# A change to a kernel

A Trainium2 kernel in raw Bass. Each change is traced through the code before it is run; then its result is given, and at the end why.

## The inputs

The reference program's inputs, by name, type and shape:

~~~text
L0_attn_x: float32 [4, 256, 256]
L0_attn_norm1_w: float32 [256]
L0_attn_left_W: float32 [256, 256]
L0_attn_left_b: float32 [256]
L0_attn_right_W: float32 [256, 256]
L0_attn_right_b: float32 [256]
L0_attn_conv_w: float32 [4, 256]
L0_attn_conv_b: float32 [256]
L0_attn_ga_W: float32 [256, 256]
L0_attn_ga_b: float32 [256]
L0_attn_gx_W: float32 [256, 256]
L0_attn_gx_b: float32 [256]
L0_attn_a_param: float32 [256]
L0_attn_out_W: float32 [256, 256]
L0_attn_out_b: float32 [256]
L0_attn_norm2_w: float32 [256]
L0_attn_up1_W: float32 [256, 768]
L0_attn_up1_b: float32 [768]
L0_attn_up2_W: float32 [256, 768]
L0_attn_up2_b: float32 [768]
L0_attn_down_W: float32 [768, 256]
L0_attn_down_b: float32 [256]
L0_ffn_gate_w: float32 [256, 8]
L0_ffn_w1: float32 [8, 256, 1024]
L0_ffn_b1: float32 [8, 1024]
L0_ffn_w2: float32 [8, 1024, 256]
L0_ffn_b2: float32 [8, 256]
L0_c: float32 [4, 256]
L0_wmod: float32 [256, 1536]
~~~

## The kernel

This version passes the check below. Parts that the changes do not touch are left out, as marked.

~~~python
from contextlib import ExitStack
import concourse.bass as bass
from concourse import mybir
ALU = mybir.AluOpType
ACT = mybir.ActivationFunctionType
F32 = mybir.dt.float32
F32R = mybir.dt.float32r
I32 = mybir.dt.int32
BF16 = mybir.dt.bfloat16
P = 128
HT = 512
CAP = 320
class Order:
    def __init__(self):
        self.filled, self.drained, self.at, self.next = [0] * 8, [0] * 8, {}, 0
    def take(self, key, drains=1, bank=None):
        b = self.next if bank is None else bank
        self.next = (b + 1) % 8
        self.filled[b] += 1
        self.at[key] = (b, self.filled[b], self.drained[b])
        self.drained[b] += drains
    def loop(self, key, bank):
        self.at[key] = (bank, self.filled[bank], self.drained[bank])
class Steps:
    def __init__(self, engine, sem):
        self.engine, self.sem, self.n = engine, sem, 0
    def mark(self, ins):
        ins.then_inc(self.sem, 1)
        self.n += 1
        return self.n
    def need(self, n):
        self.engine.wait_ge(self.sem, n)
    def link(self, ins):
        self.need(self.mark(ins))
def adaln_block(nc, I, out):
    B, S, D = I["L0_attn_x"].shape
    H = I["L0_attn_left_W"].shape[1]
    F = I["L0_attn_up1_W"].shape[1]
    _, E = I["L0_ffn_gate_w"].shape
    FE = I["L0_ffn_w1"].shape[2]
    T = B * S
    NH = T // HT
    TT = T // P
    TH = HT // P
    BH = HT // S
    KD, KH, KF, KE = D // P, H // P, F // P, FE // P
    TAPS = I["L0_attn_conv_w"].shape[0]
    PAD = TAPS - 1
# ... lines 49 to 57 left out
    order = Order()
    for key in ["cT", "mod_a", ("xh", 0, 0), ("xh", 0, 1), ("ms", 0), "vec", ("rb", 0), ("xh", 1, 0), ("xh", 1, 1)]:
        order.take(key, drains=2 if key[0] in ("xh", "rb") else 1)
# ... lines 61 to 71 left out
    def take_out(hf):
        for dt in range(KD):
            order.take(("out", hf, dt))
# ... lines 75 to 88 stand in the diff
    def take_down(hf):
# ... lines 90 to 118 left out
    take_up(1, 1)
    take_up(1, 2)
# ... lines 121 to 133 stand in the diff
    order.take(("busy", 1), drains=0)
    take_xh2(1)
    order.take(("logits", 1), drains=2)
# ... lines 137 to 145 left out
    with ctx:
        sem = lambda n: ctx.enter_context(nc.semaphore(n))
        bank = [ctx.enter_context(nc.psum_tensor(f"bank{b}", [P, HT], F32)) for b in range(8)]
        filled = [sem(f"bank_filled{b}") for b in range(8)]
        drained = [sem(f"bank_drained{b}") for b in range(8)]
        SA, CA, GA, SB, CB, GB = range(6)
        top = [(nc.sbuf_base + 31) // 32 * 32]
        def at(name, off, shape, dt=F32):
            return nc.alloc_sbuf_tensor_at(name, [P, *shape], dt, offset=off)
        def region(size):
            off = top[0]
            top[0] += (size + 31) // 32 * 32
            return off
        def new(name, shape, dt=F32):
            n = 4
            for s in shape:
                n *= s
            return at(name, region(n), shape, dt)
        ident = new("ident", [P])
        rows = new("rows", [P])
        rows_e = new("rows_e", [P])
        cols = new("cols", [NV])
        b1c = new("b1c", [E * KE])
        b1_now = new("b1_now", [KE])
        mod = new("mod", [2 * 5, B])
        gbb = new("gbb", [B, D])
        small = new("small", [64])
        c_row = new("c_row", [D])
        cT = new("cT", [KD, B])
# ... lines 175 to 182 left out
        before = new("before", [E, E])
        earlier, all_ones = new("earlier", [P], BF16), new("all_ones", [P], BF16)
# ... lines 185 to 194 stand in the diff
        o_xT = top[0]
        xT = new("xT", [KD, T])
# ... lines 197 to 204 left out
        raw_a = new("raw_a", [len(first), KD, D])
# ... lines 206 to 214 left out
        x_tok, x2_tok = at("x_tok", o_x, [TT, D]), at("x2_tok", o_x, [TT, D])
        o_r1 = region(2 * KF * T * 4)
        TB = KD * T * 4
# ... lines 218 to 228 left out
        wmod = at("wmod", o_r1 + 4 * TB, [KD, GB * D])
# ... lines 230 to 237 stand in the diff
        e1_hi, e1_lo = at("e1_hi", o_wm, [KD, FE], F32R), at("e1_lo", o_wm + EB, [KD, FE], F32R)
# ... lines 239 to 242 left out
        biases = at("biases", o_r1, [TT, D])
# ... lines 244 to 250 stand in the diff
            w1_hi.append(at(f"w1_hi{s}", o, [KD, FE], F32R))
            w1_lo.append(at(f"w1_lo{s}", o + EB, [KD, FE], F32R))
        for s, o in enumerate((o_n, o_wm + 2 * EB)):
# ... lines 254 to 266 stand in the diff
        xe_hi = [at(f"xe_hi{s}", o_c + 2 * s * CB4, [KD, CAP], F32R) for s in range(2)]
        xe_lo = [at(f"xe_lo{s}", o_c + (4 + 2 * s) * CB4, [KD, CAP], F32R) for s in range(2)]
        xe_tok = [at(f"xe_tok{s}", o_c + 8 * CB4 + s * ST * D * 4, [ST, D]) for s in range(2)]
        assert 12 * CB4 + 2 * ST * D * 4 <= 12 * HB and 2 * ST * D * 4 <= 4 * BH * (S + PAD) * 4
        y_tok = [at(f"y_tok{s}", o_rbuf + s * ST * D * 4, [ST, D]) for s in range(2)]
# ... lines 272 to 285 stand in the diff
        vec_in, c_in, ffn_in = sem("vec_in"), sem("c_in"), sem("ffn_in")
        wmod_in, wmod2_in, wmod3_in, vec2_in = sem("wmod_in"), sem("wmod2_in"), sem("wmod3_in"), sem("vec2_in")
        a_in = [sem(f"a_in_{n}") for n, _ in first]
        m_in = [sem(f"m_in_{n}") for n in second]
        wm_hi_done, wm_lo_done = sem("wm_hi_done"), sem("wm_lo_done")
        par_in, softplus_done = sem("par_in"), sem("softplus_done")
# ... lines 292 to 297 left out
        conv_done = sem("conv_done")
# ... lines 299 to 302 left out
        h2_hi, h2_lo = sem("h2_hi"), sem("h2_lo")
# ... lines 304 to 318 stand in the diff
        e2_hi_done, e2_lo_done = sem("e2_hi_done"), sem("e2_lo_done")
        eg_hi_done, eg_lo_done = sem("eg_hi_done"), sem("eg_lo_done")
        stored = sem("stored")
# ... lines 322 to 333 stand in the diff
            return engine.value_load(overflow[0:1, 0:1], min_val=0, max_val=1)
        def load_vectors(engine, some, done):
# ... lines 336 to 341 left out
        def _(sp):
# ... lines 343 to 361 left out
            def load_w1(e):
                sp.dma_start(e_raw1[:].rearrange("p (e k n) -> p e k n", e=1, k=KD), w1v[:, bass.ds(e, 1)]).then_inc(raw1_in, 16)
            def load_w2(e):
                sp.dma_start(e_raw2[:].rearrange("p (e k n) -> p e k n", e=1, k=KE), w2v[:, bass.ds(e, 1)]).then_inc(raw2_in, 16)
# ... lines 366 to 374 stand in the diff
            with sp.If(ov == 0):
                def rows_of(buf, e, room):
# ... lines 377 to 398 stand in the diff
                        sp.wait_ge(filled[b5], turned + e + 2)
                        load_x(e + 3)
                        sp.wait_ge(w1_lo_done, e + 3)
                        load_w1(e + 3)
# ... lines 403 to 414 stand in the diff
                    sp.wait_ge(b_scattered[hf], 16 * TH)
# ... lines 416 to 431 left out
        def _(pe):
            def begin(key):
                b, _, need = order.at[key]
                if need:
                    pe.wait_ge(drained[b], need)
                return b, bank[b]
            def end(ins, b):
                ins.then_inc(filled[b], 1)
            def until_drained(key, times=1):
                b, _, before_ = order.at[key]
                pe.wait_ge(drained[b], before_ + times)
            def transposes(key, src, n, rows_, step=P):
                b, ps = begin(key)
                for j in range(n):
                    ins = nc.tensor.transpose(ps[:, j * step:j * step + rows_], src(j), ident[0:rows_, 0:rows_])
                end(ins, b)
# ... lines 448 to 514 left out
            def stay_busy(key, w, n):
                b, ps = begin(key)
                for k in range(n):
                    ins = nc.tensor.matmul(ps[:], w[:, 0:P], w[:, 0:HT], start=True, stop=True)
                end(ins, b)
# ... lines 520 to 541 left out
            side("right", 0, 1)
# ... lines 543 to 564 stand in the diff
                pe.wait_ge(n_lo_done, KD * (hf + 1))
                product(("up1", hf, m), wm(0, KD)(m), split_of(n_hi, n_lo, hf), KD)
                product(("up2", hf, m), wm(1, KD)(m), split_of(n_hi, n_lo, hf), KD)
            def down(hf, dts=range(KD)):
                wm_ready(3)
                pe.wait_ge(v_hi_done, KF * (hf + 1))
                pe.wait_ge(v_lo_done, KF * (hf + 1))
                for dt in dts:
                    product(("down", hf, dt), wm(2, KF)(dt), split_of(v_hi, v_lo, hf), KF)
# ... lines 574 to 597 left out
            def places(hf):
                pe.wait_ge(consts2_done, 3)
                pe.wait_ge(sel_done, hf + 1)
                sel = sel_16
# ... lines 602 to 605 left out
                for t in range(t0 + TH - 1):
                    a = max(t + 1 - t0, 0)
                    n = TH + 1 - a
                    ins = nc.tensor.matmul(ps[:, a * E:(a + n) * E].rearrange("p (t e) -> p t e", e=E), all_ones[:],
# ... lines 610 to 616 stand in the diff
                end(ins, b)
            def second_biases(hf):
                until_drained(("cwT", hf))
# ... lines 620 to 638 left out
            up(1, 1)
            up(1, 2)
# ... lines 641 to 653 stand in the diff
            pe.wait_ge(w1_hi_done, 1)
            stay_busy(("busy", 1), w1_hi[0].rearrange("p k n -> p (k n)"), 6)
# ... lines 656 to 662 left out
            def all_experts():
                pe.wait_ge(h2_hi, NH * KD)
                pe.wait_ge(h2_lo, NH * KD)
                with pe.Fori(0, E) as e:
                    pe.wait_ge(e1_hi_done, e + 1)
                    pe.wait_ge(e1_lo_done, e + 1)
                    for n in range(NH * KE):
                        hf, f = n // KE, n % KE
                        b, _, need = order.at[("s1", n % 4)]
# ... lines 672 to 723 left out
            with pe.If(ov == 0):
                for j in range(2):
                    b, _, need = order.at[("rest", j)]
# ... lines 727 to 740 left out
        def _(act):
            def full(key):
                b, n, _ = order.at[key]
                act.wait_ge(filled[b], n)
                return b, bank[b]
            def until_drained(key, times=1):
                b, _, before_ = order.at[key]
# ... lines 748 to 760 stand in the diff
            def ln_root(n):
                hf = (n - 1) % NH
# ... lines 763 to 769 left out
            def mean_root(key, hf):
                b, ps = full(key)
                nc.scalar.activation(rms[:, hf, :], ps[:, 0:TH], ACT.Sqrt, bias=eps_rms, scale=1.0 / D).then_inc(drained[b], 1)
            def hi_of_n(hf, key):
                for dt in range(KD):
# ... lines 775 to 780 stand in the diff
            act.dma_start(b2_row[0:E, :], I["L0_ffn_b2"]).then_inc(ffn_in, 16)
# ... lines 782 to 831 left out
            for m in range(KH):
# ... lines 833 to 840 stand in the diff
                until_drained(("up2", n // KF, n % KF))
                nc.scalar.activation(v_hi[:, n % KF, hs[n // KF]], v_tile[n % 4], ACT.Copy).then_inc(v_hi_done, 1)
# ... lines 843 to 849 left out
            def keep_x2(hf):
                for p in range(2):
                    until_drained(("x2t", hf, p))
                    b, ps = full(("x2t", hf, p))
                    nc.scalar.activation(x2_tok[:, hf * TH + 2 * p:hf * TH + 2 * p + 2, :], ps[:].rearrange("p (q d) -> p q d", q=2),
                                         ACT.Copy).then_inc(drained[b], 1)
# ... lines 856 to 862 stand in the diff
                nc.scalar.activation(rt[:, 1, ts, :], rt[:, 0, ts, :], ACT.Exp).then_inc(exp_done, 1)
# ... lines 864 to 966 left out
        def _(dve):
            st = Steps(dve, dve_step)
            def full(key):
                b, n, _ = order.at[key]
                dve.wait_ge(filled[b], n)
                return b, bank[b]
            def until_drained(key, times=1):
                b, _, before_ = order.at[key]
                dve.wait_ge(drained[b], before_ + times)
            hs = [slice(h * HT, (h + 1) * HT) for h in range(NH)]
            nc.vector.memset(small[:, 0:1], 1.0).then_inc(consts_done, 1)
            nc.vector.memset(small[:, 1:2], 1e-5)
# ... lines 979 to 985 stand in the diff
# ... lines 986 to 991 left out
            def ln_apply(tile, dst, n, empties=None, first=0):
# ... lines 993 to 999 left out
# ... lines 1000 to 1009 stand in the diff
            ln_stats(x_tiles(0))
# ... lines 1011 to 1016 stand in the diff
                st.link(nc.vector.reciprocal(lru[:, 2, :], lru[:, 2, :]))
                st.link(nc.vector.tensor_tensor(lru[:, 2, :], lru[:, 2, :], lru[:, 1, :], ALU.mult))
# ... lines 1019 to 1050 left out
            def rms_apply(key, hf, src, w):
# ... lines 1052 to 1054 left out
                for dt in range(KD):
                    ins = nc.vector.scalar_tensor_tensor(out=xn[:, dt, hs[hf]], in0=hT[:, dt, hs[hf]], scalar=C(w, dt), in1=ps[:],
# ... lines 1057 to 1059 left out
            def rms_lo(key, hf, n):
                b, _, _ = order.at[key]
                for dt in range(KD):
                    dve.wait_ge(n_hi_done, KD * (n - 1) + dt + 1)
                    ins = nc.vector.tensor_tensor(n_lo[:, dt, hs[hf]], xn[:, dt, hs[hf]], n_hi[:, dt, hs[hf]].bitcast(F32), ALU.subtract)
# ... lines 1065 to 1073 left out
            def conv(n):
                hf, m = n // KH, n % KH
                until_drained(("right", hf, m), 2)
                for k in range(PAD):
                    ins = nc.vector.scalar_tensor_tensor(
# ... lines 1079 to 1096 left out
            def bounded(g, s1, s2):
                st.mark(nc.vector.tensor_scalar(s1, g, 0.0, 2.0, ALU.is_ge, ALU.mult))
                st.link(nc.vector.tensor_scalar(s2, g, -1.0, None, ALU.mult))
# ... lines 1100 to 1108 stand in the diff
                for k in range(hf * KH, (hf + 1) * KH):
                    until_drained(("gate", hf, k % KH, 1))
# ... lines 1111 to 1131 left out
            b, ps = full("mod_b")
# ... lines 1133 to 1138 stand in the diff
            st.need(inputs(1))
# ... lines 1140 to 1143 left out
            recur(2)
# ... lines 1145 to 1155 stand in the diff
                b, ps = full(("up2", hf, m))
                if n >= 4:
                    dve.wait_ge(v_lo_done, n - 3)
                nc.vector.scalar_tensor_tensor(out=v_tile[n % 4], in0=ps[:], scalar=C("up2_b", m), in1=g_tile[n % 4],
                                               op0=ALU.add, op1=ALU.mult).then_inc(drained[b], 1)
            def x2_of(hf):
                for dt in range(KD):
# ... lines 1163 to 1166 left out
                    for q in range(BH):
                        bb = hf * BH + q
                        xs = xT[:, dt, bb * S:(bb + 1) * S]
                        ins = nc.vector.scalar_tensor_tensor(out=xs, in0=tmp[:, 2 + dt, q * S:(q + 1) * S], scalar=M(GA, dt, bb), in1=xs,
# ... lines 1171 to 1191 left out
            big, high, both = small[:, 24:24 + TT], small[:, 40:40 + TT], small[:, 48:48 + TT]
            def across(v):
                return v.rearrange("p (t e) -> p t e", e=1).to_broadcast([P, TH, E])
            def choose(hf):
                ts = slice(hf * TH, (hf + 1) * TH)
# ... lines 1197 to 1210 left out
                sel = rt[:, 6, ts, :]
                nc.vector.tensor_scalar(sel_16[:, ts, :], rank, 2.0, None, ALU.is_lt).then_inc(sel_done, 1)
                st.link(nc.vector.tensor_scalar(sel, rank, 2.0, None, ALU.is_lt))
# ... lines 1214 to 1219 stand in the diff
                b, ps = full(("places", hf))
# ... lines 1221 to 1224 left out
                slot, sel = rt[:, 7, ts, :], rt[:, 6, ts, :]
# ... lines 1226 to 1228 left out
                until_drained(("places", hf))
                st.link(nc.vector.tensor_tensor(slot, slot, sel, ALU.mult))
                st.mark(nc.vector.tensor_reduce(high[:, ts], slot, mybir.AxisListType.X, ALU.max))
# ... lines 1232 to 1252 stand in the diff
                                        ALU.subtract).then_inc(w1_lo_done, 1)
# ... lines 1254 to 1257 left out
            for n in range(KF + 1):
# ... lines 1259 to 1263 left out
                if n == 3:
                    rms_apply(("rb2", 1), 1, ("out", 1), "norm2_w")
# ... lines 1266 to 1288 stand in the diff
            until_drained(("xr", 1, 0))
            until_drained(("xr", 1, 1))
# ... lines 1291 to 1297 left out
            for hf in range(NH):
                for k in range(2):
                    p = 2 * hf + k
# ... lines 1301 to 1323 stand in the diff
                        dve.wait_ge(xe_hi_done, e * KD + dt + 1)
                        nc.vector.tensor_tensor(xe_lo[e % 2][:, dt, :], bank[b][:, 0:CAP], xe_hi[e % 2][:, dt, :].bitcast(F32), ALU.subtract).then_inc(xe_lo_done, 1)
                def own_lo_of(e, f):
                    dve.wait_ge(own_hi_done, e * KE + f + 1)
                    nc.vector.tensor_tensor(own_lo[e % 2][:, f, :], own_raw[:, f % 4, :], own_hi[e % 2][:, f, :].bitcast(F32), ALU.subtract).then_inc(own_lo_done, 1)
# ... lines 1329 to 1338 stand in the diff
                    if e + 1 < E:
# ... lines 1340 to 1348 left out
                    if e + 1 < E:
# ... lines 1350 to 1361 stand in the diff
                for hf in range(NH):
# ... lines 1363 to 1365 left out
                with dve.Fori(0, E) as e:
# ... lines 1367 to 1372 left out
                    for t8 in range(TT):
                        b, base, before_ = order.at[("rest", t8 % 4)]
# ... lines 1375 to 1384 left out
        def _(pool):
# ... lines 1386 to 1394 left out
            nc.gpsimd.affine_select(out=earlier[:], in_=earlier[:], compare_op=ALU.is_gt, fill=0.0, base=0,
                                    pattern=[[1, P]], channel_multiplier=-1).then_inc(consts2_done, 1)
            nc.gpsimd.memset(before[:], 1.0).then_inc(pool_step, 1)
# ... lines 1398 to 1403 stand in the diff
            def lo(dst, whole, hi, done):
                nc.gpsimd.tensor_tensor(dst, whole, hi.bitcast(F32), ALU.subtract).then_inc(done, 1)
            for n in range(NH * KF):
                hf, m = n // KF, n % KF
# ... lines 1408 to 1419 stand in the diff
                pool.wait_ge(slots_done, 2 * hf + 2)
# ... lines 1421 to 1438 stand in the diff
                with pool.Fori(0, E) as e:
                    pool.wait_ge(e1_hi_done, e + 1)
                    lo(e1_lo[:], e_raw1[:].rearrange("p (k n) -> p k n", k=KD), e1_hi[:], e1_lo_done)
# ... lines 1442 to 1447 stand in the diff
    from concourse.bass_utils import run_bass_kernel_spmd
    nc = bacc.Bacc("TRN2", target_bir_lowering=False, num_devices=1)
    arrays, aps = {}, {}
    for name, a in inputs.items():
# ... lines 1452 to 1457 stand in the diff
~~~

## The check

Each version is built for the chip and then run in the instruction-level simulator with its race detector on. The run must end, and the outputs must be finite and agree with the reference within bounds. A version can fail by a data race, a semaphore race, a deadlock, NaN or inf, wrong values, a read of memory that it has not written, or a refusal by the build. The simulator fills memory that was never written with NaN and refuses most reads of bytes that still belong to an earlier tile.

## Change 1, to the kernel above

~~~diff
--- before.py
+++ after.py
@@ -75,14 +75,12 @@
     take_gates(0)
     take_side("right", 1)
     take_side("left", 1)
-    order.take("mod_b")
+    for key in ["mod_b", "gb", "b1"]:
+        order.take(key)
     take_gates(1)
-    order.take(("busy", 3), drains=0)
     take_out(0)
     order.take(("ms2", 0))
     order.take(("rb2", 0), drains=2)
-    for key in [("gb", 0), ("gb", 1), "b1"]:
-        order.take(key)
     def take_up(hf, m):
         order.take(("up1", hf, m))
         order.take(("up2", hf, m))
@@ -121,13 +119,13 @@
     take_x2t(0)
     take_up(1, 3)
     take_up(1, 4)
+    take_up(1, 5)
     take_xh2(0)
-    take_up(1, 5)
+    order.take(("down", 1, 0))
     order.take(("logits", 0), drains=2)
     take_h2t(0)
-    order.take(("down", 1, 0))
+    order.take(("down", 1, 1))
     order.take(("places", 0))
-    order.take(("down", 1, 1))
     order.take(("cwT", 0))
     take_x2t(1)
     take_biases(0)
@@ -185,10 +183,10 @@
         sel_16 = new("sel_16", [TT, E], BF16)
         slot_base = new("slot_base", [E])
         overflow = new("overflow", [1], I32)
-        unused_slots = new("unused_slots", [E])
         slot_a, slot_b = new("slot_a", [TT], I32), new("slot_b", [TT], I32)
-        row_a, row_b = new("row_a", [TT], I32), new("row_b", [TT], I32)
-        w_a, w_b = new("w_a", [TT]), new("w_b", [TT])
+        EXTRA = E + 2
+        DX = D + EXTRA
+        blank = new("blank", [(CAP + P - 1) // P, EXTRA])
         lru = new("lru", [8, KH])
         a_col = new("a_col", [KH])
         rt = new("rt", [9, TT, E])
@@ -230,8 +228,8 @@
         wmod_gb = at("wmod_gb", o_xT, [KD, D])
         bound_tmp = at("bound_tmp", o_t + 10 * HB, [2, D])
         xhat = at("xhat", o_t + 6 * HB, [TT, D])
-        o_rbuf = top[0]
-        rbuf = new("rbuf", [4, BH, S + PAD])
+        o_rbuf = region(max(4 * BH * (S + PAD), TT * DX) * 4)
+        rbuf = at("rbuf", o_rbuf, [4, BH, S + PAD])
         e_raw1 = at("e_raw1", o_raw, [EPACK])
         e_raw2 = at("e_raw2", o_raw + EB, [EPACK])
         assert 4 * EB <= 6 * NM * 4 and 2 * EB <= 3 * NM * 4
@@ -244,7 +242,7 @@
         g_hi = at("g_hi", o_r1, [KE, T], F32R)
         g_lo = at("g_lo", o_r1 + KE * T * 4, [KE, T], F32R)
         g_raw = at("g_raw", o_r1 + 2 * KE * T * 4, [4, HT])
-        acc = at("acc", o_rbuf, [TT, D])
+        acc = at("acc", o_xT, [TT, D])
         assert 2 * KE * T * 4 + 4 * HB <= 2 * KF * T * 4 + 12 * HB
         w1_hi, w1_lo, w2_hi, w2_lo = [], [], [], []
         for s, o in enumerate((o_wa, o_wm)):
@@ -254,13 +252,15 @@
             w2_hi.append(at(f"w2_hi{s}", o, [KE, D], F32R))
             w2_lo.append(at(f"w2_lo{s}", o + EB, [KE, D], F32R))
         assert 2 * EB <= 2 * NA * 4 and 4 * EB <= 6 * NM * 4 and 2 * EB <= 2 * TB
-        h2_tok = at("h2_tok", o_xT, [2, NH, 2, D])
+        h2_rows = at("h2_rows", o_rbuf, [TT, DX])
         CB4 = CAP * 4
         own_hi = [at(f"own_hi{s}", o_r1 + 2 * s * KE * CB4, [KE, CAP], F32R) for s in range(2)]
         own_lo = [at(f"own_lo{s}", o_r1 + (2 * s + 1) * KE * CB4, [KE, CAP], F32R) for s in range(2)]
-        y_a, y_b = at("y_a", o_r1 + 4 * KE * CB4, [TT, D]), at("y_b", o_xT + TB, [TT, D])
-        assert 4 * KE * CB4 + TT * D * 4 <= 2 * KF * T * 4
         ST = (CAP + P - 1) // P
+        o_g = o_r1 + 4 * KE * CB4
+        gb_rows = [at(f"gb_rows{s}", o_g + s * ST * D * 4, [ST, D]) for s in range(2)]
+        meta = at("meta", o_g + 2 * ST * D * 4, [E, ST, EXTRA])
+        assert 4 * KE * CB4 + 2 * ST * D * 4 + E * ST * EXTRA * 4 <= 2 * KF * T * 4
         LAST = CAP - (ST - 1) * P
         own_raw = at("own_raw", o_t, [4, CAP])
         o_c = o_t + 4 * CB4
@@ -272,14 +272,13 @@
         assert top[0] <= nc.sbuf_usable_end, (top[0], nc.sbuf_usable_end)
         ones = small[:, 0:1]
         eps_ln, eps_rms = small[:, 1:2], small[:, 2:3]
-        def h2_tile(t):
-            return h2_tok[:, t // 2 % 2, t // TH, t % 2, :]
         def C(name, k=0):
             return cols[:, row[name] + k:row[name] + k + 1]
         def M(which, dt, b):
             return mod[:, 2 * which + dt, b:b + 1]
         x_view = I["L0_attn_x"].rearrange("b s d -> (b s) d").rearrange("(t p) d -> p t d", p=P)
-        out_view = out.rearrange("b s d -> (b s) d").rearrange("(t p) d -> p t d", p=P)
+        out_rows = out.rearrange("b s d -> (b s) d")
+        out_view = out_rows[0:T].rearrange("(t p) d -> p t d", p=P)
         def packed(w):
             return w.rearrange("(k p) n -> p k n", p=P)
         x_in = [sem(f"x_in{h}") for h in range(NH)]
@@ -304,15 +303,16 @@
         top_done, exp_done = sem("top_done"), sem("exp_done")
         consts2_done, sel_done = sem("consts2_done"), sem("sel_done")
         overflow_done, slots_done = sem("overflow_done"), sem("slots_done")
-        rest_done, rows_done = sem("rest_done"), sem("rows_done")
+        rest_done = sem("rest_done")
+        marks_done, blank_done, blank_in = sem("marks_done"), sem("blank_done"), sem("blank_in")
+        table_in, base_in, spare_in = sem("table_in"), sem("base_in"), sem("spare_in")
+        meta_in, gb_in = [sem(f"meta_in{e}") for e in range(E)], [sem(f"gb_in{s}") for s in range(2)]
         rows_filled = sem("rows_filled")
         a_scattered, b_scattered = [sem(f"a_scattered{h}") for h in range(NH)], [sem(f"b_scattered{h}") for h in range(NH)]
         xe_in = [sem(f"xe_in{s}") for s in range(2)]
         xe_hi_done, xe_lo_done = sem("xe_hi_done"), sem("xe_lo_done")
         own_hi_done, own_lo_done = sem("own_hi_done"), sem("own_lo_done")
-        y_out = [sem(f"y_out{s}") for s in range(2)]
-        a_gathered = [sem(f"a_gathered{t}") for t in range(TT)]
-        b_gathered = [sem(f"b_gathered{t}") for t in range(TT)]
+        y_added = [sem(f"y_added{s}") for s in range(2)]
         w1_hi_done, w1_lo_done, w2_hi_done, w2_lo_done = sem("w1_hi_done"), sem("w1_lo_done"), sem("w2_hi_done"), sem("w2_lo_done")
         raw1_in, raw2_in = sem("raw1_in"), sem("raw2_in")
         e1_hi_done, e1_lo_done = sem("e1_hi_done"), sem("e1_lo_done")
@@ -322,12 +322,12 @@
         dve_step, pool_step = sem("dve_step"), sem("pool_step")
         acc_done = sem("acc_done")
         g_free, acc_turn = sem("g_free"), sem("acc_turn")
-        bias_done = sem("bias_done")
+        bias_done, gb_bounded, gbb_in = sem("bias_done"), sem("gb_bounded"), sem("gbb_in")
         abs_done, x2_half = sem("abs_done"), sem("x2_half")
         def three(m, n):
             return ((m[0], n[0]), (m[0], n[1]), (m[1], n[0]))
-        x_rows = nc.dram_tensor("x_rows", (E * T, D), F32, kind="Internal").ap()
-        y_rows = nc.dram_tensor("y_rows", (E * CAP, D), F32, kind="Internal").ap()
+        x_rows = nc.dram_tensor("x_rows", (E * T, DX), F32, kind="Internal").ap()
+        gb_table = nc.dram_tensor("gb_table", (B, D), F32, kind="Internal").ap()
         whole = (ST - 1) * P
         def overflowed(engine):
             engine.wait_ge(overflow_done, 1)
@@ -366,9 +366,22 @@
             load_w1(0)
             load_w2(0)
             xr = I["L0_attn_x"].rearrange("b s d -> (b s) d")
-            sp.dma_start(x_rows.rearrange("(e c) d -> e c d", c=T)[:, 0:CAP],
+            by_expert = x_rows.rearrange("(e c) d -> e c d", c=T)
+            sp.dma_start(by_expert[:, 0:CAP, 0:D],
                          xr[0:CAP].rearrange("(e c) d -> e c d", e=1).to_broadcast([E, CAP, D])).then_inc(rows_filled, 16)
+            sp.dma_start(out_rows[T:T + CAP], xr[0:CAP]).then_inc(spare_in, 16)
+            sp.wait_ge(blank_done, 2)
+            for k in range(ST):
+                n = P if k < ST - 1 else LAST
+                sp.dma_start(by_expert[:, k * P:k * P + n, D:DX].rearrange("e p d -> p e d"),
+                             blank[0:n, k:k + 1, :].to_broadcast([n, E, EXTRA])).then_inc(blank_in, 16)
             sp.wait_ge(rows_filled, 16)
+            sp.wait_ge(blank_in, 16 * ST)
+            sp.wait_ge(gb_bounded, 1)
+            sp.dma_start(gb_table, c_row[0:B, :]).then_inc(table_in, 16)
+            sp.wait_ge(table_in, 16)
+            sp.dma_start(gbb[:].rearrange("p b d -> p (b d)"),
+                         gb_table.rearrange("(o b) d -> o (b d)", o=1).to_broadcast([P, B * D])).then_inc(gbb_in, 16)
             sp.wait_ge(w1_lo_done, 1)
             load_w1(1)
             ov = overflowed(sp)
@@ -377,22 +390,20 @@
                     r = buf[e * room:e * room + CAP]
                     return r[0:whole].rearrange("(k p) d -> p k d", p=P), r[whole:CAP].rearrange("(c o) d -> c o d", o=1)
                 def load_x(e):
-                    a, b = rows_of(x_rows, e, T)
+                    a, b = rows_of(x_rows[:, 0:D], e, T)
                     sp.dma_start(xe_tok[e % 2][:, 0:ST - 1, :], a).then_inc(xe_in[e % 2], 16)
                     sp.dma_start(xe_tok[e % 2][0:LAST, ST - 1:ST, :], b).then_inc(xe_in[e % 2], 16)
-                def store_y(e):
-                    for j, per in ((2, 2), (3, 1)):
-                        b, _, before_ = order.at[("rest", j)]
-                        sp.wait_ge(drained[b], before_ + (e + 1) * per)
-                    a, b = rows_of(y_rows, e, CAP)
-                    sp.dma_start(a, y_tok[e % 2][:, 0:ST - 1, :]).then_inc(y_out[e % 2], 16)
-                    sp.dma_start(b, y_tok[e % 2][0:LAST, ST - 1:ST, :]).then_inc(y_out[e % 2], 16)
+                    a, b = rows_of(x_rows[:, D:DX], e, T)
+                    sp.dma_start(meta[:, e, 0:ST - 1, :], a).then_inc(meta_in[e], 16)
+                    sp.dma_start(meta[0:LAST, e, ST - 1:ST, :], b).then_inc(meta_in[e], 16)
                 for hf in range(NH):
                     sp.wait_ge(a_scattered[hf], 16 * TH)
                 load_x(0)
                 for hf in range(NH):
                     sp.wait_ge(b_scattered[hf], 16 * TH)
                 load_x(1)
+                sp.wait_ge(rest_done, TT // 2)
+                sp.dma_start(out_view, x2_tok[:]).then_inc(base_in, 16)
                 b5, turned, _ = order.at[("rest", 1)]
                 for e in range(-1, E):
                     if e + 3 < E:
@@ -403,12 +414,8 @@
                     if e + 2 < E:
                         sp.wait_ge(w2_lo_done, e + 2)
                         load_w2(e + 2)
-                    if e >= 0:
-                        store_y(e)
-                for p in range(TT // 2):
-                    sp.wait_ge(acc_done, 2 * (p + 1))
-                    sp.dma_start(out_view[:, 2 * p:2 * p + 2, :], y_b[:, 2 * p:2 * p + 2, :]).then_inc(stored, 16)
-                sp.wait_ge(stored, 16 * (TT // 2))
+                for s in range(2):
+                    sp.wait_ge(y_added[s], 16 * ST * (E // 2))
             with sp.Else():
                 for hf in range(NH):
                     sp.wait_ge(a_scattered[hf], 16 * TH)
@@ -543,22 +550,18 @@
             side("left", 1, 1)
             pe.wait_ge(wmod2_in, 16)
             modulation("mod_b", range(2 * GA, 2 * GB))
+            pe.wait_ge(wmod3_in, 16)
+            b, ps = begin("gb")
+            for k in range(KD):
+                ins = nc.tensor.matmul(ps[0:B, 0:D], cT[:, k, :], wmod_gb[:, k, :], start=(k == 0), stop=(k == KD - 1))
+            end(ins, b)
+            pe.wait_ge(ffn_in, 16 * 3)
+            transposes("b1", lambda j: rows_e[0:E * KE, :], 1, E * KE)
             gates(1)
             pe.wait_ge(a_in[4], 16)
-            stay_busy(("busy", 3), raw_a[:, 0].rearrange("p k n -> p (k n)"), 3)
             out_products(0)
             mean_square2(0)
             spread2(0)
-            pe.wait_ge(wmod3_in, 16)
-            for g in range(2):
-                b, ps = begin(("gb", g))
-                for bb in range(2):
-                    for k in range(KD):
-                        ins = nc.tensor.matmul(ps[:, bb * D:(bb + 1) * D], cT[:, k, 2 * g + bb:2 * g + bb + 1].to_broadcast([P, P]),
-                                               wmod_gb[:, k, :], start=(k == 0), stop=(k == KD - 1))
-                end(ins, b)
-            pe.wait_ge(ffn_in, 16 * 3)
-            transposes("b1", lambda j: rows_e[0:E * KE, :], 1, E * KE)
             wm_ready(2)
             def up(hf, m):
                 pe.wait_ge(n_hi_done, KD * (hf + 1))
@@ -610,7 +613,7 @@
                                            sel[:, t:t + 1, :].to_broadcast([P, n, E]), start=False, stop=(t == t0 + TH - 2))
                 end(ins, b)
             def turn_weights(hf):
-                pe.wait_ge(top_done, hf + 1)
+                pe.wait_ge(top_done, 2 * hf + 2)
                 b, ps = begin(("cwT", hf))
                 for j in range(TH):
                     ins = nc.tensor.transpose(ps[0:E, j * P:(j + 1) * P], rt[:, 5, hf * TH + j, :], ident[:])
@@ -641,13 +644,13 @@
             x2_to_tokens(0)
             up(1, 3)
             up(1, 4)
+            up(1, 5)
             xhat2_blocks(0)
-            up(1, 5)
+            down(1, [0])
             logits(0)
             to_tokens("h2t", 0, hT)
-            down(1, [0])
+            down(1, [1])
             places(0)
-            down(1, [1])
             turn_weights(0)
             x2_to_tokens(1)
             second_biases(0)
@@ -748,13 +751,12 @@
                 act.wait_ge(drained[b], before_ + times)
             hs = [slice(h * HT, (h + 1) * HT) for h in range(NH)]
             act.dma_start(c_row[0:B, :], I["L0_c"]).then_inc(c_in, 16)
-            act.dma_start(a_col[:].rearrange("p (k o) -> p k o", o=1), I["L0_attn_a_param"].rearrange("(k p o) -> p k o", p=P, o=1), allow_slow_non_contiguous=True).then_inc(par_in, 16)
             act.dma_start(wmod[:, :, 0:2 * D], packed(I["L0_wmod"])[:, :, 0:2 * D]).then_inc(wmod_in, 16)
+            act.dma_start(a_col[:].rearrange("p (k o) -> p k o", o=1), I["L0_attn_a_param"].rearrange("(k p o) -> p k o", p=P, o=1),
+                          allow_slow_non_contiguous=True).then_inc(par_in, 16)
             act.wait_ge(consts_done, 2)
             act.wait_ge(c_in, 16)
             nc.scalar.activation(c_sig[0:B, :], c_row[0:B, :], ACT.Sigmoid).then_inc(sigmoid_done, 1)
-            act.wait_ge(abs_done, 1)
-            nc.scalar.activation(lru[:, 1, :], lru[:, 1, :], ACT.Sigmoid).then_inc(abs_done, 1)
             def m_hi(n):
                 act.wait_ge(m_in[n], 16)
                 nc.scalar.activation(wm_hi[:, n], raw_m[:, n], ACT.Copy).then_inc(wm_hi_done, 1)
@@ -775,6 +777,8 @@
                     until_drained(key, dt + 1)
                     nc.scalar.activation(n_hi[:, dt, hs[hf]], xn[:, dt, hs[hf]], ACT.Copy).then_inc(n_hi_done, 1)
             ln_root(1)
+            act.wait_ge(abs_done, 1)
+            nc.scalar.activation(lru[:, 1, :], lru[:, 1, :], ACT.Sigmoid).then_inc(abs_done, 1)
             load_vectors(act, names[0::2], vec_in)
             act.dma_start(rows_e[0:E * KE, :], I["L0_ffn_b1"].rearrange("e (k p) -> (e k) p", p=P)).then_inc(ffn_in, 16)
             act.dma_start(gate_w[:], packed(I["L0_ffn_gate_w"])).then_inc(ffn_in, 16)
@@ -833,8 +837,8 @@
                 gate_functions(1, m)
             decays(1)
             squares(0, "out", 1)
+            mean_root(("ms2", 0), 0)
             roots(1)
-            mean_root(("ms2", 0), 0)
             hi_of_n(0, ("rb2", 0))
             act.wait_ge(y_done, KH)
             def v_hi_of(n):
@@ -856,7 +860,7 @@
             def keep_h2(hf):
                 for p in range(2):
                     b, ps = full(("h2t", hf, p))
-                    nc.scalar.activation(h2_tok[:, p, hf, :, :], ps[:].rearrange("p (q d) -> p q d", q=2), ACT.Copy).then_inc(drained[b], 1)
+                    nc.scalar.activation(h2_rows[:, hf * TH + 2 * p:hf * TH + 2 * p + 2, 0:D], ps[:].rearrange("p (q d) -> p q d", q=2), ACT.Copy).then_inc(drained[b], 1)
             def numerators(hf):
                 ts = slice(hf * TH, (hf + 1) * TH)
                 until_drained(("logits", hf), 2)
@@ -979,7 +983,6 @@
             nc.vector.memset(small[:, 2:3], 1e-8).then_inc(consts_done, 1)
             pads = st.mark(nc.vector.memset(rbuf[:, :, :, 0:PAD], 0.0))
             for e in range(E):
-                st.mark(nc.vector.memset(unused_slots[:, e:e + 1], float(e * (T - CAP))))
                 slot_base_ready = st.mark(nc.vector.memset(slot_base[:, e:e + 1], float(e * T + 1)))
             dve.sem_inc(g_free, 4)
             def ln_stats(tile):
@@ -1000,10 +1003,6 @@
                 return last
             def x_tiles(hf):
                 return [(j, x_tok[:, j, :]) for j in range(hf * TH, (hf + 1) * TH)]
-            a_par = a_col[:]
-            dve.wait_ge(par_in, 16)
-            st.link(nc.vector.tensor_scalar(lru[:, 1, :], a_par, -1.0, None, ALU.mult))
-            nc.vector.tensor_tensor(lru[:, 1, :], lru[:, 1, :], a_par, ALU.min).then_inc(abs_done, 1)
             dve.wait_ge(sigmoid_done, 1)
             nc.vector.tensor_tensor(c_row[0:B, :], c_row[0:B, :], c_sig[0:B, :], ALU.mult).then_inc(silu_done, 1)
             dve.wait_ge(x_in[0], 16)
@@ -1011,6 +1010,10 @@
             b, ps = full("cT")
             nc.vector.tensor_copy(cT[:], ps[:, 0:KD * B].rearrange("p (k b) -> p k b", k=KD)).then_inc(drained[b], 1)
             ln_apply(x_tiles(0), xhat, 1).then_inc(xhat_done, 1)
+            a_par = a_col[:]
+            dve.wait_ge(par_in, 16)
+            st.link(nc.vector.tensor_scalar(lru[:, 1, :], a_par, -1.0, None, ALU.mult))
+            nc.vector.tensor_tensor(lru[:, 1, :], lru[:, 1, :], a_par, ALU.min).then_inc(abs_done, 1)
             def softplus():
                 dve.wait_ge(abs_done, 2)
                 st.link(nc.vector.tensor_scalar(lru[:, 2, :], lru[:, 1, :], -1.0, 2.0, ALU.mult, ALU.add))
@@ -1100,9 +1103,6 @@
                 st.link(nc.vector.tensor_tensor(s2, s2, g, ALU.max))
                 st.link(nc.vector.tensor_scalar(s2, s2, 0.25, None, ALU.max))
                 st.link(nc.vector.scalar_tensor_tensor(out=g, in0=s1, scalar=-1.0, in1=s2, op0=ALU.add, op1=ALU.mult))
-            def bounded_rows(g):
-                until_drained(("gb", g // 2))
-                bounded(gbb[:, g, :], bound_tmp[:, 0, :], bound_tmp[:, 1, :])
             def u_of(k):
                 return ui[:, k % KH, hs[k // KH]]
             def inputs(hf):
@@ -1133,6 +1133,10 @@
             nc.vector.tensor_copy(mod[:, 2 * GA:2 * GB, :], ps[:, 2 * GA * B:2 * GB * B].rearrange("p (j b) -> p j b", b=B)).then_inc(drained[b], 1)
             until_drained("mod_b")
             st.mark(nc.vector.tensor_scalar(mod[:, 2 * CB:2 * CB + 2, :], mod[:, 2 * CB:2 * CB + 2, :], 1.0, None, ALU.add))
+            b, ps = full("gb")
+            nc.vector.tensor_copy(c_row[0:B, :], ps[0:B, 0:D]).then_inc(drained[b], 1)
+            b, ps = full("b1")
+            nc.vector.tensor_copy(b1c[:], ps[:, 0:E * KE]).then_inc(drained[b], 1)
             st.need(ready)
             recur(0)
             recur(1)
@@ -1145,11 +1149,8 @@
             recur(3)
             bounded(mod[:, 2 * GA:2 * GA + 2, :], small[:, 8:16].rearrange("p (k b) -> p k b", k=2),
                     small[:, 16:24].rearrange("p (k b) -> p k b", k=2))
-            for g in range(2):
-                b, ps = full(("gb", g))
-                nc.vector.tensor_copy(gbb[:, 2 * g:2 * g + 2, :], ps[:].rearrange("p (b d) -> p b d", b=2)).then_inc(drained[b], 1)
-            b, ps = full("b1")
-            nc.vector.tensor_copy(b1c[:], ps[:, 0:E * KE]).then_inc(drained[b], 1)
+            bounded(c_row[0:B, :], bound_tmp[0:B, 0, :], bound_tmp[0:B, 1, :])
+            dve.sem_inc(gb_bounded, 1)
             def v_of(n):
                 hf, m = n // KF, n % KF
                 until_drained(("up1", hf, m))
@@ -1214,6 +1215,7 @@
                 st.link(nc.vector.tensor_tensor(rt[:, 3, ts, :], sel, pe_, ALU.mult))
                 st.link(nc.vector.tensor_reduce(big[:, ts], rt[:, 3, ts, :], mybir.AxisListType.X, ALU.add))
                 st.link(nc.vector.reciprocal(big[:, ts], big[:, ts]))
+                nc.vector.tensor_tensor(h2_rows[:, ts, D:D + E], rt[:, 3, ts, :], across(big[:, ts]), ALU.mult).then_inc(top_done, 1)
                 nc.vector.tensor_tensor(rt[:, 5, ts, :], rt[:, 3, ts, :], across(big[:, ts]), ALU.mult).then_inc(top_done, 1)
             def slots(hf):
                 ts = slice(hf * TH, (hf + 1) * TH)
@@ -1232,21 +1234,6 @@
                 st.link(nc.vector.tensor_reduce(both[:, ts], slot, mybir.AxisListType.X, ALU.add))
                 nc.vector.scalar_tensor_tensor(out=slot_a[:, ts], in0=both[:, ts], scalar=-1.0, in1=high[:, ts], op0=ALU.add, op1=ALU.subtract).then_inc(slots_done, 1)
                 nc.vector.tensor_scalar(slot_b[:, ts], high[:, ts], -1.0, None, ALU.add).then_inc(slots_done, 1)
-            def two_results():
-                slot, sel, here = rt[:, 7, :, :], rt[:, 6, :, :], rt[:, 8, :, :]
-                wide = lambda v: v.rearrange("p (t e) -> p t e", e=1).to_broadcast([P, TT, E])
-                dve.wait_ge(top_done, NH)
-                dve.wait_ge(slots_done, 2 * NH)
-                for w, is_it in ((w_b, ALU.is_equal), (w_a, ALU.is_lt)):
-                    st.link(nc.vector.tensor_tensor(here, slot, wide(high), is_it))
-                    st.link(nc.vector.tensor_tensor(here, here, rt[:, 5, :, :], ALU.mult))
-                    st.link(nc.vector.tensor_reduce(w[:], here, mybir.AxisListType.X, ALU.add))
-                st.link(nc.vector.tensor_tensor(here, slot, unused_slots[:].rearrange("p (t e) -> p t e", t=1).to_broadcast([P, TT, E]), ALU.subtract))
-                st.link(nc.vector.tensor_tensor(here, here, sel, ALU.mult))
-                st.mark(nc.vector.tensor_reduce(high, here, mybir.AxisListType.X, ALU.max))
-                st.link(nc.vector.tensor_reduce(both, here, mybir.AxisListType.X, ALU.add))
-                nc.vector.scalar_tensor_tensor(out=row_a[:], in0=both, scalar=-1.0, in1=high, op0=ALU.add, op1=ALU.subtract).then_inc(rows_done, 1)
-                nc.vector.tensor_scalar(row_b[:], high, -1.0, None, ALU.add).then_inc(rows_done, 1)
             def w1_lo_of(e):
                 dve.wait_ge(w1_hi_done, e + 1)
                 nc.vector.tensor_tensor(w1_lo[e % 2][:], e_raw1[:].rearrange("p (k n) -> p k n", k=KD), w1_hi[e % 2][:].bitcast(F32),
@@ -1266,23 +1253,18 @@
                     m_lo(2)
                 if n == 4:
                     rms_lo(("rb2", 1), 1, 2)
-                if n == 5:
-                    bounded_rows(0)
             until_drained(("xr", 0, 0))
             until_drained(("xr", 0, 1))
             x2_of(0)
             v_of(KF + 1)
             w1_lo_of(0)
-            bounded_rows(1)
             v_of(KF + 2)
-            bounded_rows(2)
             ln_stats(x2_tiles(0))
             v_of(KF + 3)
             second_norm(0)
             v_of(KF + 4)
+            v_of(KF + 5)
             modulate("xh2", 0, CB, SB)
-            v_of(KF + 5)
-            bounded_rows(3)
             centre(0)
             choose(0)
             slots(0)
@@ -1301,23 +1283,17 @@
                     until_drained(("b2", hf, k))
                     until_drained(("h2t", hf, k))
                     until_drained(("x2t", hf, 1), 2)
+                    if p == 0:
+                        dve.wait_ge(gbb_in, 16)
                     g = gbb[:, 2 * p * P // S:2 * p * P // S + 1, :].to_broadcast([P, 2, D])
                     bits = biases[:, 2 * p:2 * p + 2, :]
-                    st.link(nc.vector.tensor_tensor(bits, bits, h2_tok[:, k, hf, :, :], ALU.add))
+                    st.link(nc.vector.tensor_tensor(bits, bits, h2_rows[:, 2 * p:2 * p + 2, 0:D], ALU.add))
                     st.link(nc.vector.tensor_tensor(bits, bits, g, ALU.mult))
                     nc.vector.tensor_tensor(x2_tok[:, 2 * p:2 * p + 2, :], x2_tok[:, 2 * p:2 * p + 2, :], bits, ALU.add).then_inc(rest_done, 1)
-            two_results()
             dve.wait_ge(rest_done, TT // 2)
             at_branch = st.n
             ov = overflowed(dve)
             with dve.If(ov == 0):
-                def times_gb(y, w, gathered, t):
-                    dve.wait_ge(gathered[t], 16)
-                    st.link(nc.vector.scalar_tensor_tensor(out=y[:, t, :], in0=y[:, t, :], scalar=w[:, t:t + 1],
-                                                           in1=gbb[:, t * P // S, :], op0=ALU.mult, op1=ALU.mult))
-                def add_a(t):
-                    times_gb(y_a, w_a, a_gathered, t)
-                    return st.mark(nc.vector.tensor_tensor(x2_tok[:, t, :], x2_tok[:, t, :], y_a[:, t, :], ALU.add))
                 def x_lo(e):
                     for dt in range(KD):
                         b, base, _ = order.at[("rest", dt)]
@@ -1329,10 +1305,14 @@
                 def keep_y(e, k):
                     n = P if k < ST - 1 else LAST
                     b, base, _ = order.at[("rest", 2 + k % 2)]
-                    if e >= 2 and k == 0:
-                        dve.wait_ge(y_out[e % 2], 32 * (e // 2))
+                    if k == 0:
+                        if e >= 2:
+                            dve.wait_ge(y_added[e % 2], 16 * ST * (e // 2))
+                        dve.wait_ge(meta_in[e], 32)
+                        dve.wait_ge(gb_in[e % 2], 16 * ST * (e // 2 + 1))
                     dve.wait_ge(filled[b], e * (1 if k % 2 else 2) + base + k // 2 + 1)
-                    nc.vector.tensor_copy(y_tok[e % 2][0:n, k, :], bank[b][0:n, 0:D]).then_inc(drained[b], 1)
+                    nc.vector.scalar_tensor_tensor(out=y_tok[e % 2][0:n, k, :], in0=bank[b][0:n, 0:D], scalar=meta[0:n, e, k, e:e + 1],
+                                                   in1=gb_rows[e % 2][0:n, k, :], op0=ALU.mult, op1=ALU.mult).then_inc(drained[b], 1)
                 x_lo(0)
                 w1_lo_of(1)
                 for e in range(-1, E):
@@ -1350,12 +1330,6 @@
                         w2_lo_of(e + 1)
                     if e >= 0:
                         keep_y(e, 2)
-                for t in range(TT):
-                    a_added = add_a(t)
-                st.need(a_added)
-                for t in range(TT):
-                    times_gb(y_b, w_b, b_gathered, t)
-                    nc.vector.tensor_tensor(y_b[:, t, :], x2_tok[:, t, :], y_b[:, t, :], ALU.add).then_inc(acc_done, 1)
             with dve.Else():
                 st.n = at_branch
                 nc.vector.memset(acc[:], 0.0).then_inc(acc_turn, 1)
@@ -1398,6 +1372,9 @@
             pool.wait_ge(pool_step, 1)
             nc.gpsimd.affine_select(out=before[:], in_=before[:], compare_op=ALU.is_gt, fill=0.0, base=0,
                                     pattern=[[1, E], [-1, E]], channel_multiplier=0).then_inc(ident_done, 1)
+            nc.gpsimd.memset(blank[:], 0.0).then_inc(blank_done, 1)
+            pool.wait_ge(blank_done, 1)
+            nc.gpsimd.iota(blank[:].bitcast(I32)[:, :, E:E + 1], [[P, ST], [1, 1]], base=T, channel_multiplier=1).then_inc(blank_done, 1)
             def until_drained(key, times=1):
                 b, _, before_ = order.at[key]
                 pool.wait_ge(drained[b], before_ + times)
@@ -1408,12 +1385,11 @@
                 pool.wait_ge(v_hi_done, n + 1)
                 lo(v_lo[:, m, hs[hf]], v_tile[n % 4], v_hi[:, m, hs[hf]], v_lo_done)
             def scatter(t, slots_, done):
-                nc.gpsimd.indirect_dma_start(x_rows, bass.IndirectOffsetOnAxis(ap=slots_[:, t:t + 1], axis=0), h2_tile(t), None).then_inc(done, 16)
-            def gather(t, y, rows_, slots_, done):
-                nc.gpsimd.indirect_dma_start(y[:, t, :], None, rows_, bass.IndirectOffsetOnAxis(ap=slots_[:, t:t + 1], axis=0)).then_inc(done, 16)
+                nc.gpsimd.indirect_dma_start(x_rows, bass.IndirectOffsetOnAxis(ap=slots_[:, t:t + 1], axis=0), h2_rows[:, t, :], None).then_inc(done, 16)
             def to_experts(hf):
                 for p in range(2):
                     until_drained(("h2t", hf, p))
+                pool.wait_ge(top_done, 2 * hf + 1)
                 pool.wait_ge(slots_done, 2 * hf + 1)
                 for j in range(TH):
                     scatter(hf * TH + j, slot_a, a_scattered[hf])
@@ -1421,18 +1397,40 @@
                 for j in range(TH):
                     scatter(hf * TH + j, slot_b, b_scattered[hf])
             pool.wait_ge(rows_filled, 16)
+            pool.wait_ge(blank_in, 16 * ST)
+            pool.wait_ge(marks_done, 2)
             to_experts(0)
             to_experts(1)
+            pool.wait_ge(table_in, 16)
+            pool.wait_ge(spare_in, 16)
             ov = overflowed(pool)
             with pool.If(ov == 0):
-                pool.wait_ge(y_out[0], 32 * (E // 2))
-                pool.wait_ge(y_out[1], 32 * (E // 2 - 1))
-                pool.wait_ge(rows_done, 2)
-                for t in range(TT):
-                    gather(t, y_a, y_rows[0:(E - 1) * CAP], row_a, a_gathered[t])
-                pool.wait_ge(y_out[1], 32 * (E // 2))
-                for t in range(TT):
-                    gather(t, y_b, y_rows, row_b, b_gathered[t])
+                spans = [(k, P if k < ST - 1 else LAST) for k in range(ST)]
+                ids = meta[:].bitcast(I32)
+                def gather_gb(e):
+                    pool.wait_ge(meta_in[e], 32)
+                    if e >= 2:
+                        for j, per in ((2, 2), (3, 1)):
+                            b, _, before_ = order.at[("rest", j)]
+                            pool.wait_ge(drained[b], before_ + (e - 1) * per)
+                    for k, n in spans:
+                        nc.gpsimd.indirect_dma_start(gb_rows[e % 2][0:n, k, :], None, gb_table,
+                                                     bass.IndirectOffsetOnAxis(ap=ids[0:n, e, k, E + 1:EXTRA], axis=0)).then_inc(gb_in[e % 2], 16)
+                def add_y(e):
+                    if e >= 1:
+                        pool.wait_ge(y_added[(e - 1) % 2], 16 * ST * ((e - 1) // 2 + 1))
+                    for k, n in spans:
+                        b, _, before_ = order.at[("rest", 2 + k % 2)]
+                        pool.wait_ge(drained[b], before_ + e * (1 if k % 2 else 2) + k // 2 + 1)
+                        nc.gpsimd.indirect_dma_start(out_rows, bass.IndirectOffsetOnAxis(ap=ids[0:n, e, k, E:E + 1], axis=0),
+                                                     y_tok[e % 2][0:n, k, :], None, compute_op=ALU.add).then_inc(y_added[e % 2], 16)
+                gather_gb(0)
+                gather_gb(1)
+                pool.wait_ge(base_in, 16)
+                for e in range(E):
+                    add_y(e)
+                    if e + 2 < E:
+                        gather_gb(e + 2)
             with pool.Else():
                 b, n, _ = order.at[("busy", 2)]
                 pool.wait_ge(filled[b], n)
@@ -1442,6 +1440,7 @@
                     pool.wait_ge(e2_hi_done, e + 1)
                     lo(e2_lo[:], e_raw2[:].rearrange("p (k n) -> p k n", k=KE), e2_hi[:], e2_lo_done)
 _OUT_SHAPE = (4, 256, 256)
+_ROOM_SHAPE = (6, 256, 256)
 def kernel(**inputs):
     import numpy as np
     import concourse.bacc as bacc
@@ -1452,6 +1451,6 @@
         a = np.ascontiguousarray(a)
         arrays[f"in_{name}"] = a
         aps[name] = nc.dram_tensor(f"in_{name}", a.shape, mybir.dt.from_np(a.dtype), kind="ExternalInput").ap()
-    out = nc.dram_tensor("out_x", _OUT_SHAPE, F32, kind="ExternalOutput").ap()
+    out = nc.dram_tensor("out_x", _ROOM_SHAPE, F32, kind="ExternalOutput").ap()
     adaln_block(nc, aps, out)
-    return run_bass_kernel_spmd(nc, [arrays], core_ids=[0]).results[0]["out_x"]
+    return run_bass_kernel_spmd(nc, [arrays], core_ids=[0]).results[0]["out_x"][0:_OUT_SHAPE[0]]
~~~

### Trace

1. Hunks in order.
- Lines 75-88: one "gb" bank fill instead of two. "gb" and "b1" move before take_gates(1), and ("busy", 3) goes.
- 121-133: up(1, 5) moves before xh2(0), and the down(1, ·) fills move.
- 185: unused_slots, row_a/b and w_a/b go; EXTRA = E+2, DX = D+EXTRA and `blank` arrive.
- 230-266: o_rbuf becomes a region sized for rbuf or [TT, DX]. acc moves to o_xT, h2_rows replaces h2_tok at o_rbuf, and gb_rows and meta replace y_a and y_b.
- 272-333: out_rows; new semaphores marks_done, blank_done, blank_in, table_in, base_in, spare_in, meta_in, gb_in, y_added, gb_bounded and gbb_in; DRAM tensors x_rows (wider) and gb_table.
- 366-414: SP fills x_rows' extra columns and spare output rows, writes and broadcasts gb_table, loads meta, stores the base output and waits for y_added.
- 543-653: PE order follows the takes; "gb" becomes one product of B rows; turn_weights waits 2*hf+2.
- 748-860: ACT moves the a_col load, the abs Sigmoid and mean_root; keep_h2 writes h2_rows[..., 0:D].
- 979-1361: DVE moves abs, drains "gb" into c_row, bounds it, writes h2_rows[:, ts, D:D+E], drops two_results and the gathers, and scales in keep_y.
- 1398-1442: Pool fills blank, scatters h2_rows, waits for marks_done, gathers gb_rows and accumulates into out.
- End: output has 6 planes, sliced to 4.

2. Bank order. The takes run mod_b, gb, b1, gates(1), out(0), ms2, rb2. PE runs modulation("mod_b"), begin("gb"), transposes("b1"), gates(1), out_products(0), mean_square2(0), spread2(0). Later the takes run up(1,5), xh2(0), down(1,0), logits, h2t, down(1,1), places, cwT; PE issues them in exactly that order. Each of gb and b1 has a single drain on DVE, and one take counts one. The bank numbering agrees.

3. Can the earlier down(1, [0]) block? It waits for `v_hi_done` and `v_lo_done` at 2*KF. DVE now does v_of(KF+5) before modulate("xh2", 0, ...). PE issues up(1, 5) before xhat2_blocks(0), so v_of's input does not depend on anything after it. Pool's v_lo loop precedes its scatter waits. No cycle appears here.

4. The moved abs chain. ACT runs ln_root(1), then waits abs_done 1. DVE runs ln_stats, the cT copy, and ln_apply(x_tiles(0), xhat, 1), then posts abs_done. The DVE post comes after work that needs nothing of ACT's beyond ln_root(1), which ACT has issued already. This order is sound.

5. c_row. `nc.vector.tensor_copy(c_row[0:B, :], ps[0:B, 0:D])` overwrites the silu input of cT. PE's cT transposes precede the gb product on PE, and DVE waits for filled, so the earlier read is ordered. The later bounded(c_row ...) has no until_drained("gb"), so is this a same-engine read of a value not yet landed? The Trainium skill's VectorE page says the drain alone does not make that safe, and a semaphore is wanted. Between them stands bounded(mod ...), whose st.link calls wait on later DVE instructions before the c_row read; a later completion on that in-order pipe stands behind the copy. Then `dve.sem_inc(gb_bounded, 1)` follows a linked last instruction. It closes on those waits.

6. top_done. choose(hf) now increments twice: first for h2_rows[:, ts, D:D+E], second for rt[:, 5]. hf = 0 gives 1 and 2; hf = 1 gives 3 and 4. turn_weights waits 2 and 4, to_experts waits 1 and 3. Both thresholds match their writers in order.

7. Space and overlap. With T = 1024, D = 256, S = 256, TT = 8 and TB = KD*T*4 = 8192, acc of 8*256*4 = 8192 bytes fits xT. h2_rows takes 8*DX*4 bytes, a little over 8 KiB, near rbuf's size, so growth is small. y_tok shares o_rbuf with h2_rows; keep_y waits meta_in[e], whose loads follow SP's waits for both scatters, so h2_rows has been read by then.

8. Who writes all of h2_rows? A row has D + E + 2 columns. `keep_h2` writes 0:D. choose writes D:D+E. Columns D+E (the output row index that `ids[0:n, e, k, E:E + 1]` reads) and D+E+1 (the batch index, E+1:EXTRA) have no writer in any hunk. `blank` carries an iota in its column E, but that goes to x_rows' defaults through SP, not to h2_rows. A token's scatter would read bytes there that nothing wrote as h2_rows. Could an omitted line write them? h2_rows is a name the diff introduces, so untouched lines cannot mention it, and the hunk offsets agree throughout, leaving no hidden hunk.

9. The semaphore that should guard those columns: `marks_done, blank_done, blank_in = sem("marks_done"), ...` creates it, and Pool waits `pool.wait_ge(marks_done, 2)` before to_experts(0). Search every added line for an increment of a new semaphore: blank_done gets two from Pool (memset and iota); blank_in 16*ST from SP; table_in, gbb_in, spare_in, base_in and meta_in from SP; gb_in and y_added from Pool; gb_bounded from DVE. No `then_inc(marks_done, ...)` and no sem_inc on it exists. The name is also new, so no omitted old line can increment it. Its value stays 0 and the wait for 2 never passes.

10. Consequences. Pool has passed rows_filled (16) and blank_in (48 with ST = 3), whose SP chain needs blank_done 2, then stops. No scatter is issued. SP in either branch waits `sp.wait_ge(a_scattered[hf], 16 * TH)`, so it stops too. In the no-overflow branch DVE's x_lo and PE wait for xe data that load_x never brings. The end is unreachable on any input and schedule.

11. Remaining places. SP's blank store waits blank_done 2, so Pool's iota is complete; iota's largest value is 1024 + 256 + 127 = 1407, inside 1536 output rows. gbb is written by the broadcast after table_in, and DVE waits gbb_in at p == 0. add_y waits for each previous expert's accumulates, as the skill's DMA page requires for accumulates on the same bytes. out_view's base store is awaited through base_in. The indirect accumulate is issued from Pool, which that page allows. No earlier refusal or race shows in the printed lines.

12. Weighing. The unwritten columns of step 8 are a fault too, but no scatter ever reads them, since the wait of step 9 comes first. That wait is certain on every schedule, and nothing certain precedes it. The forecast is a hang: Pool stuck on marks_done, with SP, PE, DVE and ACT stuck behind it.

Verdict before the run: it deadlocks (chance of passing: 2 in 100).

### Result

The version deadlocked.

~~~text
DeadlockException: Deadlock detected!
simulate(): machine quiescent with 39 timeline(s) still parked — deadlock:
  core 0 I-191: parked on SemWait { wait: SyncWait { sync_type: semaphore, id: 182, ant_name: Some("a_scattered0"), wait_mode: sem_ge_imm, wait_value: Some(64), wait_reg: None }, receive_overhead_ns: 0 }
  core 0 I-2746: parked on SemWait { wait: SyncWait { sync_type: semaphore, id: 104, ant_name: Some("bank_filled4"), wait_mode: sem_ge_imm, wait_value: Some(13), wait_reg: None }, receive_overhead_ns: 8 }
  core 0 I-3810: parked on SemWait { wait: SyncWait { sync_type: semaphore, id: 188, ant_name: Some("xe_hi_done"), wait_mode: sem_ge_imm, wait_value: Some(1), wait_reg: None }, receive_overhead_ns: 7 }
[cut]
~~~

## Trying a fix

Step 9 names the fault: nothing increments `marks_done`. The cut message shows `a_scattered0` below 64 and DVE's `xe_hi_done` wait for 1, both behind Pool's stop. A repair must also write step 8's two columns, after `rbuf`'s last use: after Pool's `v_lo` loop.

~~~diff
--- before.py
+++ after.py
@@ -1399,4 +1399,8 @@
             pool.wait_ge(rows_filled, 16)
             pool.wait_ge(blank_in, 16 * ST)
+            marks = h2_rows[:].bitcast(I32)
+            nc.gpsimd.iota(marks[:, :, D + E:D + E + 1], [[P, TT], [1, 1]], base=0, channel_multiplier=1).then_inc(marks_done, 1)
+            nc.gpsimd.iota(marks[:, :, D + E + 1:DX].rearrange("p (b q) o -> p b q o", b=B), [[1, B], [0, TT // B], [1, 1]],
+                           base=0, channel_multiplier=0).then_inc(marks_done, 1)
             pool.wait_ge(marks_done, 2)
             to_experts(0)
~~~

Two iotas supply both integer columns and exactly two increments: the token row `t * P + p`, and the batch `t // 2`. Pool reaches them after its last `v_hi_done` wait, which likely stands behind every conv read of `rbuf`; left-out lines decide that. The written columns are disjoint from those of ACT and DVE. The four-dimension view, or the zero step in iota's pattern, may be refused, and the scatter, gather and accumulate path has never run here. Chance of passing: 76 in 100.

The patched version passed the check.

The run confirms that the hang is gone and that the iotas build and give right values; the patched version was not run on a chip. The patch cures the fault: it supplies both increments and both columns. Neither iota was tried alone. The cause's "DVE's `xe_hi_done` wait" is only likely, since the message names no engine, and the order after `rbuf`'s uses was a guess at left-out lines. The iotas do not run until the `v_lo` loop is over; a place before that loop, behind a wait on `conv_done`, may also serve, but the lines that increment `conv_done` are left out.

## Why change 1 failed

The deciding rule, from the code and the message, is that a semaphore wait needs increments that reach its value. Before the change Pool waited only for `rows_filled` ahead of `to_experts(0)`, and SP's fill of `x_rows` increments that; the scattered rows held only the D columns that `keep_h2` writes. The Trainium skill's page on debugging hangs lists unsatisfiable semaphore waits as a cause, so a chip would hang too (not run).

The trace in hindsight. Step 9 decided it, and step 10 foresaw SP's wait on the first scatters.

Step 7 is false where it says the meta loads "follow SP's waits for both scatters". `load_x(0)`, which increments `meta_in[0]`, follows only the `a_scattered` waits; the `b_scattered` waits come after it, before `load_x(1)`. So `meta_in[0]` alone does not order `keep_y(0, ...)` after the second scatters. Another wait may: `keep_y` also waits for `gb_in[e % 2]`, whose gathers Pool issues after both scatters. The patched version has these same lines and passed.

Step 8's unwritten columns were a second real fault in the code, hidden by the hang; the patched version writes them. No run shows that fault alone.

To carry over. When a change adds a semaphore and a wait on it, find the increments that reach the waited value; when it widens a row that is scattered whole, find the writer of every new column.
